# Two graph convolutions and an edge-message graph layer with normalisation

A Trainium2 kernel in raw Bass, and a series of changes to it. Each change is traced through the code, then its result is given.

The kernel runs a chain of blocks over 6250 nodes, held as 49 node blocks of 128 and padded to 13 groups of four. It builds dense adjacency tiles in `adj`, applies two graph convolutions and a normalisation, then forms per-edge messages through one-hot matmuls and sums them per node. In the block after `norm_block("n2", True)`, TensorE, ScalarE and VectorE pass groups through buffers such as `hs`, `hv`, `hw` and `zt`, two slots each, while PSUM tiles hold the matmul results. Counting semaphores order most hand-overs: an instruction that carries `then_inc` adds 1 when it completes, each DMA adds 16, and the consumer waits for a threshold, usually one computed from the group or block number. A flag in `ctl` selects between the tabled path and a serial path over edges.

## The inputs

The reference program's inputs, by name, type and shape:

~~~text
x: float32 [6250, 128]
src: int32 [200000]
dst: int32 [200000]
L0_gnn_W1: float32 [128, 128]
L0_gnn_b1: float32 [128]
L0_gnn_W2: float32 [128, 128]
L0_gnn_b2: float32 [128]
L1_gnn_W_neigh: float32 [128, 128]
L1_gnn_b_neigh: float32 [128]
L1_gnn_W_edge: float32 [128, 256]
L1_gnn_b_edge: float32 [128]
L1_gnn_W_lin: float32 [128, 256]
L1_gnn_b_lin: float32 [128]
~~~

## The kernel

This version passes the check below. Parts that the changes do not touch are left out, as marked.

~~~python
from contextlib import ExitStack
import concourse.bass as bass
from concourse import mybir
P = 128
N_NODES, N_EDGES, D = 6250, 200000, 128
NB = -(-N_NODES // P)
LAST = N_NODES - (NB - 1) * P
G = 4
NG = -(-NB // G)
NBP = NG * G
GC = G * P
CH = 7
NCH = NB // CH
WIN, WC = 36, 9
NWC = WIN // WC
FULL_G = N_EDGES // (P * P)
TAIL = N_EDGES - FULL_G * P * P
TAIL_ROWS, TAIL_EDGES = TAIL // P, TAIL % P
EG = FULL_G + 1
NT = EG * P
PAD_DST = 200 * P
EPS = 1e-5
def gnn(nc, x, src, dst, W1, b1, W2, b2, Wn, bn, We, be, Wl, bl, out):
    f32, bf16, i32, u8 = mybir.dt.float32, mybir.dt.bfloat16, mybir.dt.int32, mybir.dt.uint8
    u16 = mybir.dt.uint16
    f32r = mybir.dt.float32r
    ALU = mybir.AluOpType
    ACT = mybir.ActivationFunctionType
    AX = mybir.AxisListType
    ds = bass.ds
    adj = nc.dram_tensor("adj", (NG, NCH, P, CH, GC), bf16, kind="Internal").ap()
    rows = nc.dram_tensor("slot_rows", (2, NB, NB, P // 2), u16, kind="Internal").ap()
    src1 = src.rearrange("(o e) -> o e", o=1)
    dst1 = dst.rearrange("(o e) -> o e", o=1)
    ctx = ExitStack()
    with ctx:
        def sb(name, shape, dt, c=ctx):
            return c.enter_context(nc.sbuf_tensor(name, shape, dt))
        def ps(name, shape, c):
            return c.enter_context(nc.psum_tensor(name, shape, f32))
        def sem(name):
            return ctx.enter_context(nc.semaphore(name))
        def wait(eng, s, value):
            if not isinstance(value, int) or value > 0:
                eng.wait_ge(s, value)
        xN = sb("xN", [P, NBP, D], f32)
        hT = sb("hT", [P, NBP * P], f32)
        dinvT = sb("dinvT", [P, NBP * P], f32)
        tab = sb("tab", [P, NB, 2, NB], bf16)
# ... lines 50 to 63 left out
        FLAG = 60
# ... lines 65 to 69 left out
        with c0:
# ... lines 71 to 77 left out
            with c1:
# ... lines 79 to 96 left out
                with nc.Block() as block:
# ... lines 98 to 114 left out
                    def _(act):
# ... lines 116 to 124 left out
                        for t, w in enumerate((WnT, Wl1T, Wl2T)):
                            act.wait_ge(s_wt, t + 1)
                            nc.scalar.activation(w[:, :], pW[t][:, 0:D], ACT.Copy).then_inc(s_wtout, 1)
                        act.wait_ge(s_w2, 1)
                        for t, (w, scale) in enumerate(((W12, 1.0), (W22, 2.0), (ber, 1.0))):
# ... lines 130 to 158 left out
                    def _(dve):
# ... lines 160 to 178 left out
                        nc.vector.tensor_reduce(tmax[:, :], blkD[:, :, :], axis=AX.X,
                                                op=ALU.max).then_inc(s_dvec, 1)
                        dve.wait_ge(s_dvec, 8)
                        nc.vector.tensor_scalar(blkS[:, :, :].bitcast(f32), eS[:, :, :], 1.0, None,
# ... lines 183 to 235 left out
            with c1:
# ... lines 237 to 260 left out
                with nc.Block() as block:
                    @block.vector
                    def _(dve):
                        def encode(b, p):
                            t0 = dve.value_load(ctl[0:1, ds(b, 1)], min_val=0, max_val=NT - WIN)
                            wait(dve, q_slot, b - 1)
                            nc.vector.tensor_scalar(kk[p][:, :], keyC[:, ds(t0, WIN)], dbase[:, ds(b, 1)], None,
                                                    ALU.subtract).then_inc(q_kk, 1)
                            dve.wait_ge(q_kk, b + 1)
                            nc.vector.tensor_tensor(oh[p][:, :, :], iotaS[:, :, :],
# ... lines 271 to 299 left out
                        place(0, 0)
                        def two(b):
                            encode(b + 1, 0)
                            place(b, 1)
                            encode(b + 2, 1)
                            place(b + 1, 0)
# ... lines 306 to 314 left out
                        nc.vector.tensor_reduce(stat[:, 1:2], cntB[:, :, :], axis=AX.XY,
                                                op=ALU.max).then_inc(q_stat, 1)
                        dve.wait_ge(q_stat, 2)
                        nc.vector.tensor_scalar(stat[:, 2:3], stat[:, 1:2], float(P), None,
# ... lines 319 to 326 left out
                        def values(b, p):
                            t0 = pool.value_load(ctl[0:1, ds(b, 1)], min_val=0, max_val=NT - WIN)
                            pool.wait_ge(q_oh, b + 1)
                            nc.gpsimd.tensor_tensor(val[p][:, 1], oh[p][:, :, :],
                                                    idD[:, ds(t0, WIN)].unsqueeze(1).to_broadcast([P, NB, WIN]),
                                                    ALU.mult).then_inc(q_vd, 1)
# ... lines 333 to 337 left out
                    def _(pe):
# ... lines 339 to 378 left out
                        fill(0, 0)
                        def two(b):
                            count(b + 1, 0)
                            fill(b, 1)
                            count(b + 2, 1)
                            fill(b + 1, 0)
# ... lines 385 to 391 left out
                    def _(act):
                        def leave(b, p):
                            act.wait_ge(q_bkt, b + 1)
                            nc.scalar.activation(cntB[:, ds(b, 1), :], pB[:, 0:NB].unsqueeze(1),
                                                 ACT.Copy).then_inc(q_bktout, 1)
                            act.wait_ge(q_slot, b + 1)
                            nc.scalar.activation(tab[:, ds(b, 1)].rearrange("p o v s -> p (o v s)"),
                                                 pS[p][:, 0:2 * NB], ACT.Copy).then_inc(q_tab, 1)
                        def row(b, p):
                            act.wait_ge(q_row, b + 1)
                            wait(act, q_rowdma[p], (b - p) * 16)
                            nc.scalar.activation(rowS[p][:, :], pR[0:2 * NB, 0:P], ACT.Copy).then_inc(q_rowout, 1)
                        leave(0, 0)
                        row(0, 0)
                        leave(1, 1)
                        row(1, 1)
                        with act.Fori(1, NB // 2) as i:
                            leave(i * 2, 0)
                            row(i * 2, 0)
                            leave(i * 2 + 1, 1)
                            row(i * 2 + 1, 1)
                        leave(NB - 1, 0)
                        row(NB - 1, 0)
                    @block.sync
                    def _(sp):
                        def save(b, p):
                            sp.wait_ge(q_rowout, b + 1)
                            for v in range(2):
                                sp.dma_start(rows[v][:, ds(b, 1), :].rearrange("s o r -> s (o r)"),
                                             rowS[p][v * NB:(v + 1) * NB, :].bitcast(u16)).then_inc(q_rowdma[p], 16)
                        with sp.Fori(0, NB // 2) as i:
                            save(i * 2, 0)
                            save(i * 2 + 1, 1)
                        save(NB - 1, 0)
                        sp.wait_ge(q_rowdma0, 32 * (NB // 2 + 1))
                        sp.wait_ge(q_rowdma1, 32 * (NB // 2))
        def norm_block(name, add_hT):
            cn = ExitStack()
            with cn:
                st = sb(name + "_st", [P, NBP, 6], f32, cn)
                mv = sb(name + "_mv", [P, NBP, 2], f32, cn)
                std = sb(name + "_std", [P, NBP], f32, cn)
                rstd = sb(name + "_rstd", [P, NBP], f32, cn)
                xn = [sb(f"{name}_xn{i}", [P, G, D], f32, cn) for i in range(2)]
                pN = [ps(f"{name}_p{i}", [P, GC], cn) for i in range(2)]
# ... lines 437 to 439 left out
                with nc.Block() as block:
                    @block.vector
                    def _(dve):
                        if add_hT:
                            def add(g, p):
                                dve.wait_ge(n_ht, g + 1)
                                nc.vector.tensor_tensor(
                                    xN[:, ds(g * G, G), :], xN[:, ds(g * G, G), :],
                                    pH[p][:, :].rearrange("p (k d) -> p k d", d=D), ALU.add).then_inc(n_add, 1)
# ... lines 449 to 457 left out
                        nc.vector.tensor_tensor(mv[:, :, 0], st[:, :, 1], st[:, :, 4], ALU.add).then_inc(n_mv, 1)
                        nc.vector.tensor_tensor(mv[:, :, 1], st[:, :, 1], st[:, :, 4], ALU.subtract).then_inc(n_mv, 1)
                        nc.vector.tensor_tensor(rstd[:, :], st[:, :, 2], st[:, :, 5], ALU.add).then_inc(n_mv, 1)
                        dve.wait_ge(n_mv, 3)
# ... lines 462 to 488 left out
                    def _(pe):
                        if add_hT:
                            def back(g, p):
                                wait(pe, n_add, g - 1)
                                for k in range(G):
                                    last = nc.tensor.transpose(pH[p][:, k * P:(k + 1) * P], hcopy(k, p),
                                                               ident[:, :])
                                last.then_inc(n_ht, 1)
                            def hcopy(k, p):
                                return xn[p][:, k, :]
                            def back_all(g, p):
                                pe.wait_ge(n_out, g + 1)
                                back(g, p)
# ... lines 502 to 507 left out
                        def turn(g, p):
                            pe.wait_ge(n_xn, g + 1)
                            wait(pe, n_out, g - 1 + (NG if add_hT else 0))
                            for k in range(G):
                                last = nc.tensor.transpose(pN[p][:, k * P:(k + 1) * P], xn[p][:, k, :],
                                                           ident[:, :])
                            last.then_inc(n_tr, 1)
# ... lines 515 to 521 left out
                    def _(act):
                        if add_hT:
                            def fetch(g, p):
                                wait(act, n_ht, g - 1)
                                nc.scalar.activation(xn[p][:, :, :].rearrange("p k d -> p (k d)"),
                                                     hT[:, ds(g * GC, GC)], ACT.Copy).then_inc(n_out, 1)
                            fetch(0, 0)
                            fetch(1, 1)
# ... lines 530 to 534 left out
                        nc.scalar.activation(std[:, :], mv[:, :, 1], ACT.Sqrt, bias=epsC[:, 0:1]
                                             ).then_inc(n_std, 1)
                        def leave(g, p):
                            act.wait_ge(n_tr, g + 1)
                            nc.scalar.activation(hT[:, ds(g * GC, GC)], pN[p][:, :], ACT.Relu).then_inc(n_out, 1)
                        with act.Fori(0, NG // 2) as i:
                            leave(i * 2, 0)
# ... lines 542 to 545 left out
        with ca:
# ... lines 547 to 556 left out
            def steps(body):
                def pair(m):
                    for t in range(2 * NCH):
                        body(m * 2 + t // NCH, t % NCH, t % 2, G)
                return pair
            with nc.Block() as block:
# ... lines 563 to 577 left out
                    def degrees(g, cols=GC):
                        dve.wait_ge(a_deg, (g + 1) * NCH)
                        nc.vector.tensor_scalar(dinvT[:, ds(g * GC, cols)], pD[:, 0:cols], 1.0, None,
                                                ALU.add).then_inc(a_dcopy, 1)
# ... lines 582 to 610 left out
                    def invert(g):
                        dve.wait_ge(a_root, g + 1)
                        nc.vector.reciprocal(dinvT[:, ds(g * GC, GC)], sroot[:, :]).then_inc(a_dcopy, 1)
                        dve.drain().then_inc(a_done, 1)
# ... lines 615 to 651 left out
                def _(act):
                    flag = act.value_load(ctl[0:1, FLAG:FLAG + 1], min_val=0, max_val=1)
                    def leave(g, c, p, nj):
                        n = g * NCH + c
                        wait(act, a_dma[p], (n - p) * 8)
                        wait(act, a_deg, n - 1)
                        for i in range(CH):
                            act.wait_ge(a_mm, n * CH + i + 1)
                            nc.scalar.activation(blk[p][:, i, 0:nj * P], pA[i][:, 0:nj * P], ACT.Copy,
                                                 accum_out=cntP[:, ds(g, 1), c * CH + i]).then_inc(a_ev, 1)
# ... lines 662 to 675 left out
                    def save(g, c, p, nj):
                        n = g * NCH + c
                        sp.wait_ge(a_ev, (n + 1) * CH)
                        sp.dma_start(adj[ds(g, 1), c, :, :, 0:nj * P].rearrange("o p i n -> (o p) i n"),
                                     blk[p][:, :, 0:nj * P]).then_inc(a_dma[p], 16)
# ... lines 681 to 689 left out
        def table_block(name, W):
            ct = ExitStack()
            with ct:
# ... lines 693 to 697 left out
                def part(g, k):
                    return gp[:, ds(g * G, G), k, :]
                def rows4(t):
                    return t[:, :].rearrange("p (k d) -> p k d", d=D)
# ... lines 702 to 708 left out
                with nc.Block() as block:
                    @block.vector
                    def _(dve):
                        def load(g, p):
                            wait(dve, t_mm, g - 1)
                            nc.vector.tensor_tensor(hs[p][:, :], hT[:, ds(g * GC, GC)],
                                                    dinvT[:, ds(g * GC, GC)], ALU.mult).then_inc(t_hs, 1)
                        def split(g, p):
# ... lines 717 to 719 left out
                            nc.vector.tensor_tensor(rows4(rem[p]), rows4(pG[p]), part(g, 0),
                                                    ALU.subtract).then_inc(t_rem, 1)
                            dve.wait_ge(t_mid, g + 1)
                            nc.vector.tensor_tensor(part(g, 2), rows4(rem[p]), part(g, 1),
                                                    ALU.subtract).then_inc(t_lo, 1)
                        load(0, 0)
                        load(1, 1)
                        split(0, 0)
                        def two(g):
                            load(g + 1, 0)
                            split(g, 1)
                            load(g + 2, 1)
                            split(g + 1, 0)
# ... lines 733 to 750 left out
                    def _(act):
                        def take(g, p):
                            act.wait_ge(t_mm, g + 1)
                            nc.scalar.activation(part(g, 0), rows4(pG[p]), ACT.Copy).then_inc(t_hi, 1)
                            act.wait_ge(t_rem, g + 1)
                            nc.scalar.activation(part(g, 1), rows4(rem[p]), ACT.Copy).then_inc(t_mid, 1)
                        each(act, take)
        def gcn_block(name, bias):
            cg = ExitStack()
            with cg:
# ... lines 761 to 774 left out
                with nc.Block() as block:
# ... lines 776 to 778 left out
                        def load(g, p, nj):
                            for c in range(NCH):
                                wait(sp, g_chunk, (g - 1) * NCH + c + 1)
                                sp.dma_start(ring[:, c, :, 0:nj * P],
                                             adj[ds(g, 1), c, :, :, 0:nj * P].rearrange("o p i n -> (o p) i n")
                                             ).then_inc(g_in[c], 16)
# ... lines 785 to 798 left out
                        def add(g, p, nj):
                            wait(pe, g_sc, g - 1)
                            for c in range(NCH):
                                pe.wait_ge(g_in[c], g * 16 + 16)
                                for i in range(CH):
                                    for part in range(3):
                                        last = nc.tensor.matmul(
                                            pO[p][:, 0:nj * P], gp[:, c * CH + i, part, :],
                                            ring[:, c, i, 0:nj * P], start=c == 0 and i == 0 and part == 0,
                                            stop=c == NCH - 1 and i == CH - 1 and part == 2,
                                            skip_group_check=True)
                                last.then_inc(g_chunk, 1)
                            own(g, p, nj, False).then_inc(g_mm, 1)
# ... lines 812 to 820 left out
                        def scale(g, p, nj):
                            dve.wait_ge(g_mm, g + 1)
                            wait(dve, g_out, g - 1)
                            nc.vector.tensor_tensor(sc[p][:, 0:nj * P], pO[p][:, 0:nj * P],
                                                    dinvT[:, ds(g * GC, nj * P)], ALU.mult).then_inc(g_sc, 1)
# ... lines 826 to 848 left out
                    def _(act):
                        flag = act.value_load(ctl[0:1, FLAG:FLAG + 1], min_val=0, max_val=1)
                        def leave(g, p, nj):
                            act.wait_ge(g_sc, g + 1)
                            nc.scalar.activation(hT[:, ds(g * GC, nj * P)], sc[p][:, 0:nj * P], ACT.Relu,
                                                 bias=bias[:, 0:1]).then_inc(g_out, 1)
                        with act.If(flag > 0):
                            each(act, leave)
        table_block("t1", W1s)
        gcn_block("g1", b1c)
        table_block("t2", W2s)
        gcn_block("g2", b2c)
        norm_block("n2", True)
        ch = ExitStack()
        with ch:
            cnt1 = sb("cnt1", [P, NBP], f32, ch)
            has = sb("has", [P, NBP], f32, ch)
            rcnt = sb("rcnt", [P, NBP], f32, ch)
            ci = ExitStack()
            with ci:
                hs, hv, hw, zt = ([sb(f"h_{n}{i}", [P, GC], f32, ci) for i in range(2)]
                                  for n in ("hs", "hv", "hw", "zt"))
                pF = [ps(f"h_pf{i}", [P, GC], ci) for i in range(2)]
                pG, pZ = ps("h_pg", [P, GC], ci), ps("h_pz", [P, GC], ci)
                pY = [ps(f"h_py{i}", [P, G, 2, D], ci) for i in range(2)]
                (h_c, h_hs, h_mm, h_y, h_v, h_hi, h_rem, h_mid, h_lo, h_t, h_t2, h_z, h_zz, h_yy, h_w) = (
                    sem("h_" + n) for n in ("c", "hs", "mm", "y", "v", "hi", "rem", "mid", "lo", "t", "t2", "z",
                                            "zz", "yy", "w"))
                def four(t):
                    return t.rearrange("p (k d) -> p k d", d=D)
                with nc.Block() as block:
                    @block.scalar
                    def _(act):
                        def copy(g, p):
                            wait(act, h_mm, g - 1)
                            nc.scalar.activation(hs[p][:, :], hT[:, ds(g * GC, GC)], ACT.Copy).then_inc(h_hs, 1)
                        def bias(g, p):
                            act.wait_ge(h_mm, g + 1)
                            wait(act, h_y, g - 1)
                            nc.scalar.activation(hw[p][:, :], pF[p][:, :], ACT.Identity,
                                                 bias=bnc[:, 0:1]).then_inc(h_t, 1)
                            act.wait_ge(h_v, g + 1)
                            nc.scalar.activation(gp[:, ds(g * G, G), 0, :], four(hv[p][:, :]),
                                                 ACT.Copy).then_inc(h_hi, 1)
                            act.wait_ge(h_t, g + 1)
                            nc.scalar.activation(hT.rearrange("p (n c) -> p n c", c=P)[:, ds(g * G, G), :],
                                                 four(hw[p][:, :]), ACT.Copy).then_inc(h_t2, 1)
                            act.wait_ge(h_rem, g + 1)
                            nc.scalar.activation(gp[:, ds(g * G, G), 1, :], four(hv[p][:, :]),
                                                 ACT.Copy).then_inc(h_mid, 1)
                        copy(0, 0)
                        copy(1, 1)
                        bias(0, 0)
                        def two(g):
                            copy(g + 1, 0)
                            bias(g, 1)
                            copy(g + 2, 1)
                            bias(g + 1, 0)
                        two(1)
                        with act.Fori(1, (NG - 3) // 2) as i:
                            two(i * 2 + 1)
                        copy(NG - 1, 0)
                        bias(NG - 2, 1)
                        bias(NG - 1, 0)
                    @block.tensor
                    def _(pe):
                        def mul(g, p):
                            pe.wait_ge(h_hs, g + 1)
                            wait(pe, h_t, g - 1)
                            wait(pe, h_v, g)
                            wait(pe, h_z, g)
                            nc.tensor.matmul(pF[p][:, :], WnT[:, :], hs[p][:, :], start=True, stop=True)
                            for k in range(G):
                                for o, W in ((pG, WnT), (pZ, Wl1T)):
                                    last = nc.tensor.matmul(o[:, k * D:(k + 1) * D],
                                                            hs[p][:, k * P:(k + 1) * P], W[:, :],
                                                            start=True, stop=True)
                            last.then_inc(h_mm, 1)
                        def through(g, p):
                            pe.wait_ge(h_t, g + 1)
                            wait(pe, h_w, 2 * g - 2)
                            for k in range(G):
                                last = nc.tensor.matmul(pY[p][:, k, :, :], hw[p][:, k * P:(k + 1) * P],
                                                        Wout[:, 0:2, :], start=True, stop=True)
                            last.then_inc(h_y, 1)
                        mul(0, 0)
                        mul(1, 1)
                        through(0, 0)
                        def two(g):
                            mul(g + 1, 0)
                            through(g, 1)
                            mul(g + 2, 1)
                            through(g + 1, 0)
                        two(1)
                        with pe.Fori(1, (NG - 3) // 2) as i:
                            two(i * 2 + 1)
                        mul(NG - 1, 0)
                        through(NG - 2, 1)
                        through(NG - 1, 0)
                    @block.vector
                    def _(dve):
                        nc.vector.memset(cnt1[:, :], 0.0).then_inc(h_c, 1)
                        dve.wait_ge(h_c, 1)
                        nc.vector.tensor_copy(cnt1[:, 0:NB], cntN[:, :]).then_inc(h_c, 1)
                        dve.wait_ge(h_c, 2)
                        nc.vector.tensor_scalar(has[:, :], cnt1[:, :], 1.0, None, ALU.min).then_inc(h_c, 1)
                        dve.wait_ge(h_c, 3)
                        nc.vector.tensor_scalar(cnt1[:, :], cnt1[:, :], 1.0, None, ALU.max).then_inc(h_c, 1)
                        dve.wait_ge(h_c, 4)
                        nc.vector.reciprocal(rcnt[:, :], cnt1[:, :]).then_inc(h_c, 1)
                        dve.wait_ge(h_c, 5)
                        def add(g, p, added):
                            nc.vector.tensor_tensor(xN[:, ds(g * G, G), :], xN[:, ds(g * G, G), :],
                                                    four(zt[p][:, :]), ALU.add).then_inc(added, 1)
                        def first(g, p):
                            dve.wait_ge(h_mm, g + 1)
                            wait(dve, h_mid, g - 1)
                            wait(dve, h_lo, g - 1)
                            nc.vector.tensor_tensor(four(hv[p][:, :]), four(pG[:, :]),
                                                    bnr[:, :].unsqueeze(1).to_broadcast([P, G, D]),
                                                    ALU.add).then_inc(h_v, 1)
                            wait(dve, h_yy, 2 * g - 2)
                            nc.vector.tensor_tensor(four(zt[p][:, :]), four(pZ[:, :]),
                                                    blr[:, :].unsqueeze(1).to_broadcast([P, G, D]),
                                                    ALU.add).then_inc(h_z, 1)
                            dve.wait_ge(h_z, g + 1)
                            add(g, p, h_zz)
                        def second(g, p):
                            dve.wait_ge(h_hi, g + 1)
                            dve.wait_ge(h_v, g + 1)
                            nc.vector.tensor_tensor(four(hv[p][:, :]), four(hv[p][:, :]),
                                                    gp[:, ds(g * G, G), 0, :], ALU.subtract).then_inc(h_rem, 1)
                            dve.wait_ge(h_y, g + 1)
                            for k, f in enumerate((rcnt, has)):
                                if k == 0:
                                    dve.wait_ge(h_zz, g + 1)
                                else:
                                    dve.wait_ge(h_yy, 2 * g + 1)
                                nc.vector.tensor_tensor(four(zt[p][:, :]), pY[p][:, :, k, :],
                                                        f[:, ds(g * G, G)].unsqueeze(2).to_broadcast([P, G, D]),
                                                        ALU.mult).then_inc(h_w, 1)
                                dve.wait_ge(h_w, 2 * g + k + 1)
                                add(g, p, h_yy)
                            dve.wait_ge(h_mid, g + 1)
                            dve.wait_ge(h_rem, g + 1)
                            nc.vector.tensor_tensor(gp[:, ds(g * G, G), 2, :], four(hv[p][:, :]),
                                                    gp[:, ds(g * G, G), 1, :], ALU.subtract).then_inc(h_lo, 1)
                        first(0, 0)
                        def two(g):
                            first(g + 1, 1)
                            second(g, 0)
                            first(g + 2, 0)
                            second(g + 1, 1)
                        two(0)
                        with dve.Fori(1, NG // 2) as i:
                            two(i * 2)
                        second(NG - 1, 0)
            posT = dinvT
            cr = ExitStack()
            with cr:
                COLS = CH * P
                sumT = sb("sumT", [P, NBP * P], f32, cr)
                idr = [sumT[:, :].bitcast(u8)[:, c * 2 * COLS:(c + 1) * 2 * COLS] for c in range(NCH)]
                agg0 = NCH * 2 * COLS // 4
                agg = sumT[:, agg0:agg0 + 2 * D].rearrange("p (v d) -> p v d", v=2)
                dif = sb("dif", [P, 1], f32, cr)
                pick = [sb(f"pick{i}", [P, 2 * COLS], bf16, cr) for i in range(2)]
                put = [sb(f"put{i}", [P, P, CH], f32r, cr) for i in range(2)]
                msg = [sb(f"msg{i}", [P, CH, 2, 2, D], f32r, cr) for i in range(2)]
                nega = [sb(f"nega{i}", [P, 3, D], bf16, cr) for i in range(2)]
                pD = [ps(f"pD{i}", [P, 2 * G, P], cr) for i in range(2)]
                pAg = ps("pAg", [P, 2, D], cr)
                pTr = ps("pTr", [P, 2, P], cr)
                e_in = [sem(f"e_in{c}") for c in range(NCH)]
                e_pick, e_put, e_neg, e_gath, e_hi, e_low, e_sum, e_agg, e_tr, e_out = (
                    sem("e_" + n) for n in ("pick", "put", "neg", "gath", "hi", "low", "sum", "agg", "tr", "out"))
                def each(eng, body):
                    body(0, 0, True, False)
                    body(1, 1, False, False)
                    with eng.Fori(1, NB // 2) as i:
                        body(i * 2, 0, False, False)
                        body(i * 2 + 1, 1, False, False)
                    body(NB - 1, 0, False, True)
                with nc.Block() as block:
                    @block.sync
                    def _(sp):
                        flag = sp.value_load(ctl[0:1, FLAG:FLAG + 1], min_val=0, max_val=1)
                        def load(a):
                            for c in range(NCH):
                                wait(sp, e_pick, (a - 1) * NCH + c + 1)
                                for v in range(2):
                                    sp.dma_start(idr[c][:, v * COLS:(v + 1) * COLS].bitcast(u16),
                                                 rows[v][ds(a, 1), c * CH:(c + 1) * CH, :]
                                                 .rearrange("o b r -> (o b r)").partition_broadcast(P)
                                                 ).then_inc(e_in[c], 16)
                        with sp.If(flag > 0):
                            load(0)
                            with sp.Fori(1, NB) as a:
                                load(a)
                    @block.vector
                    def _(dve):
                        flag = dve.value_load(ctl[0:1, FLAG:FLAG + 1], min_val=0, max_val=1)
                        def one_hot_nodes(a, c, q):
                            p = (q + c) % 2
                            dve.wait_ge(e_in[c], a * 32 + 32)
                            wait(dve, e_gath, a * NCH + c - 1)
                            nc.vector.tensor_scalar(pick[p][:, :], idr[c], idCol[:, 0:1], None,
                                                    ALU.is_equal).then_inc(e_pick, 1)
                        def one_hot_slots(a, c, q):
                            p = (q + c) % 2
                            wait(dve, e_sum, a * NCH + c - 1)
                            nc.vector.tensor_tensor(
                                put[p][:, :, :], iotaN[:, :, :],
                                tab[:, c * CH:(c + 1) * CH, 0, ds(a, 1)].rearrange("p b o -> p (b o)")
                                .unsqueeze(1).to_broadcast([P, P, CH]), ALU.is_equal).then_inc(e_put, 1)
                        def low(a, c, q):
                            p = (q + c) % 2
                            dve.wait_ge(e_hi, (a * NCH + c) * 2 + 1)
                            nc.vector.tensor_tensor(msg[p][:, :, 1, 1, :], pD[p][:, 0:CH, :],
                                                    msg[p][:, :, 0, 1, :].bitcast(f32),
                                                    ALU.subtract).then_inc(e_low, 1)
                            dve.wait_ge(e_hi, (a * NCH + c) * 2 + 2)
                            nc.vector.scalar_tensor_tensor(
                                out=msg[p][:, :, 1, 0, :], in0=pD[p][:, 0:CH, :], scalar=0.0,
                                in1=msg[p][:, :, 0, 0, :].bitcast(f32), op0=ALU.max,
                                op1=ALU.subtract).then_inc(e_low, 1)
                        def block_of(a, q, first, last):
                            def ahead(make, c):
                                if c < NCH:
                                    make(a, c, q)
                                elif not last:
                                    make(a + 1, c - NCH, 1 - q)
                            if first:
                                one_hot_nodes(0, 0, 0)
                                one_hot_nodes(0, 1, 0)
                                one_hot_slots(0, 0, 0)
                            for c in range(NCH):
                                low(a, c, q)
                                ahead(one_hot_nodes, c + 2)
                                ahead(one_hot_slots, c + 1)
                        with dve.If(flag > 0):
                            each(dve, block_of)
                        with dve.Else():
# ... lines 1092 to 1094 left out
                            with dve.Fori(0, N_EDGES) as e:
                                s = dve.value_load(src1[0:1, ds(e, 1)], min_val=0, max_val=N_NODES - 1)
                                d = dve.value_load(dst1[0:1, ds(e, 1)], min_val=0, max_val=N_NODES - 1)
                                nc.vector.tensor_tensor(dif[:, :], hT[:, ds(d, 1)], hT[:, ds(s, 1)],
                                                        ALU.subtract)
                                dve.drain()
# ... lines 1101 to 1107 left out
                    def _(pe):
                        flag = pe.value_load(ctl[0:1, FLAG:FLAG + 1], min_val=0, max_val=1)
                        def gather(a, c, q):
                            p = (q + c) % 2
                            pe.wait_ge(e_pick, a * NCH + c + 1)
                            wait(pe, e_low, (a * NCH + c - 1) * 2)
                            if c == 0:
                                pe.wait_ge(e_neg, a + 1)
# ... lines 1116 to 1124 left out
                        def total(a, c, q):
                            p = (q + c) % 2
                            pe.wait_ge(e_put, a * NCH + c + 1)
                            pe.wait_ge(e_hi, (a * NCH + c + 1) * 2)
                            pe.wait_ge(e_low, (a * NCH + c + 1) * 2)
                            if c == 0:
                                wait(pe, e_agg, a)
# ... lines 1132 to 1138 left out
                        def turn(a):
                            pe.wait_ge(e_agg, a + 1)
                            wait(pe, e_out, a * 2)
                            for v in range(2):
                                last = nc.tensor.transpose(pTr[:, v, :], agg[:, v, :], ident[:, :])
                            last.then_inc(e_tr, 1)
                        def block_of(a, q, first, last):
                            if first:
                                gather(0, 0, 0)
                            for c in range(NCH):
                                if c + 1 < NCH:
                                    gather(a, c + 1, q)
                                elif not last:
                                    gather(a + 1, 0, 1 - q)
                                total(a, c, q)
                                if c == 1 and not first:
                                    turn(a - 1)
                            if last:
                                turn(a)
# ... lines 1158 to 1160 left out
                    def _(act):
                        flag = act.value_load(ctl[0:1, FLAG:FLAG + 1], min_val=0, max_val=1)
                        def negate(a, q):
                            wait(act, e_sum, (a - 1) * NCH)
                            nc.scalar.activation(nega[q][:, :, :], gp[:, ds(a, 1), :, :].rearrange(
                                "p o t d -> p (o t) d"), ACT.Copy, scale=-1.0).then_inc(e_neg, 1)
                        def first_parts(a, c, q):
                            p = (q + c) % 2
                            act.wait_ge(e_gath, a * NCH + c + 1)
                            wait(act, e_sum, a * NCH + c - 1)
                            nc.scalar.activation(msg[p][:, :, 0, 1, :], pD[p][:, 0:CH, :],
                                                 ACT.Copy).then_inc(e_hi, 1)
                            act.wait_ge(e_hi, (a * NCH + c) * 2 + 1)
                            nc.scalar.activation(msg[p][:, :, 0, 0, :], msg[p][:, :, 0, 1, :].bitcast(f32),
                                                 ACT.Relu).then_inc(e_hi, 1)
                        def sums(a):
                            act.wait_ge(e_sum, (a + 1) * NCH)
                            wait(act, e_tr, a)
                            nc.scalar.activation(agg[:, :, :], pAg[:, :, :], ACT.Copy).then_inc(e_agg, 1)
                        def save(a):
                            act.wait_ge(e_tr, a + 1)
                            nc.scalar.activation(posT[:, ds(a * P, P)], pTr[:, 0, :], ACT.Copy).then_inc(e_out, 1)
                            nc.scalar.activation(hT[:, ds(a * P, P)], pTr[:, 1, :], ACT.Copy).then_inc(e_out, 1)
                        def block_of(a, q, first, last):
                            if first:
                                negate(0, 0)
                            for c in range(NCH):
                                first_parts(a, c, q)
                                if c == 0 and not first:
                                    sums(a - 1)
                                if c == 2 and not first:
                                    save(a - 1)
                                if c == 3 and not last:
                                    negate(a + 1, 1 - q)
                            if last:
                                sums(a)
                                save(a)
# ... lines 1198 to 1206 left out
            def each(eng, body):
                body(0, 0)
                body(1, 1)
                with eng.Fori(1, NB // 2) as i:
                    body(i * 2, 0)
                    body(i * 2 + 1, 1)
                body(NB - 1, 0)
            with nc.Block() as block:
                @block.scalar
                def _(act):
                    def load(b, p):
                        wait(act, f_mm, b - 1)
                        for k, t in enumerate((posT, hT)):
                            last = nc.scalar.activation(hb[p][:, k, :], t[:, ds(b * P, P)], ACT.Copy)
                        last.then_inc(f_in, 1)
                    each(act, load)
                @block.tensor
                def _(pe):
                    def mul(b, p):
                        pe.wait_ge(f_in, b + 1)
                        wait(pe, f_u2, b - 1)
                        nc.tensor.matmul(pO[p][:, 0:D], hb[p][:, 0, :], W22[:, :], start=True, stop=False)
                        nc.tensor.matmul(pO[p][:, 0:D], hb[p][:, 1, :], WD[:, :], start=False,
                                         stop=True).then_inc(f_mm, 1)
                    each(pe, mul)
                @block.vector
                def _(dve):
                    def leave(b, p):
                        dve.wait_ge(f_mm, b + 1)
                        wait(dve, f_u3, b - 1)
                        nc.vector.scalar_tensor_tensor(out=u2[p][:, :], in0=ber[:, :], scalar=cntN[:, ds(b, 1)],
                                                       in1=pO[p][:, 0:D], op0=ALU.mult,
                                                       op1=ALU.add).then_inc(f_u2, 1)
                        dve.wait_ge(f_u2, b + 1)
                        wait(dve, f_dma[p], (b - p) * 8)
                        nc.vector.scalar_tensor_tensor(out=u3[p][:, :], in0=u2[p][:, :], scalar=rcnt[:, ds(b, 1)],
                                                       in1=xN[:, ds(b, 1), :].rearrange("p o d -> p (o d)"),
                                                       op0=ALU.mult, op1=ALU.add).then_inc(f_u3, 1)
# ... lines 1245 to 1247 left out
                    def save(b, p, n=P):
                        sp.wait_ge(f_u3, b + 1)
                        sp.dma_start(out[ds(b * P, n), :], u3[p][0:n, :]).then_inc(f_dma[p], 16)
# ... lines 1251 to 1256 left out
_NAMES = ("x", "src", "dst", "L0_gnn_W1", "L0_gnn_b1", "L0_gnn_W2", "L0_gnn_b2", "L1_gnn_W_neigh",
          "L1_gnn_b_neigh", "L1_gnn_W_edge", "L1_gnn_b_edge", "L1_gnn_W_lin", "L1_gnn_b_lin")
def kernel(**inputs):
# ... lines 1260 to 1264 left out
    for name in _NAMES:
        a = np.ascontiguousarray(inputs[name])
        arrays["in_" + name] = a
        args.append(nc.dram_tensor("in_" + name, a.shape, mybir.dt.from_np(a.dtype), kind="ExternalInput").ap())
    out = nc.dram_tensor("out", (N_NODES, D), mybir.dt.float32, kind="ExternalOutput").ap()
# ... lines 1270 to 1273 left out
~~~

## The check

Each version is built for the chip and then run in the instruction-level simulator with its race detector on. The run must end, and the outputs must be finite and agree with the reference within bounds. A version can fail by a data race (a PSUM bank conflict among them), a semaphore race, a deadlock, NaN or inf, wrong values, a read of memory that it has not written, or a refusal by the build. The simulator fills memory that was never written with NaN and refuses most reads of bytes that still belong to an earlier tile.

## Change 1, to the kernel above

~~~diff
--- before.py
+++ after.py
@@ -967,7 +967,7 @@
                             nc.vector.tensor_tensor(four(hv[p][:, :]), four(pG[:, :]),
                                                     bnr[:, :].unsqueeze(1).to_broadcast([P, G, D]),
                                                     ALU.add).then_inc(h_v, 1)
-                            wait(dve, h_yy, 2 * g - 2)
+                            wait(dve, h_zz, 3 * g - 3)
                             nc.vector.tensor_tensor(four(zt[p][:, :]), four(pZ[:, :]),
                                                     blr[:, :].unsqueeze(1).to_broadcast([P, G, D]),
                                                     ALU.add).then_inc(h_z, 1)
~~~

The change makes `first(g, p)` wait on `h_zz` for `3 * g - 3`, in place of `h_yy` for `2 * g - 2`, before it writes `zt[p]`. Two things are to be checked: whether every read of `zt[p]` by the `add` calls of group `g - 2` has finished before that write, and whether the increments that `add` gives `h_zz` before `first(g, p)` reach `3 * g - 3`.

`add(g, p, added)` reads `zt[p]` and raises whichever semaphore it is handed. `first(g, p)` calls it once with `h_zz`, and `second(g, p)` calls it twice with `h_yy`. At `g = 2` the buffer is `zt[0]`, which three `add` calls of group 0 read. The threshold `3 * g - 3` is 3, yet only one of those three reads is counted in `h_zz`, so the new wait does not count the two reads in `second(0, 0)`.

DVE issues `first(0, 0)`, `first(1, 1)`, `second(0, 0)`, then `first(2, 0)`. For groups 0 and 1 the thresholds are -3 and 0, which `wait` drops. When `first(2, 0)` reaches the wait, `h_zz` has one increment from each of the two earlier `first` calls: 2 of the 3 needed. The next increment comes from `add(g, p, h_zz)` further down the same call, behind the wait on the same engine.

DVE therefore waits for itself. `second(1, 1)` follows it and never raises `h_rem` to 2, so ACT stops in `bias(1, 1)` at `act.wait_ge(h_rem, g + 1)`, and the block cannot end.

Verdict: it deadlocks.

Result: the version deadlocked.

~~~text
DeadlockException: Deadlock detected!
simulate(): machine quiescent with 9 timeline(s) still parked — deadlock:
  Core 0: DVE waits for an instruction of its own.
  The program has branches, so an instruction said to be still to come may never run.
  Core 0: DVE is stuck at I-10484 (TensorTensor, kernel.py:971): h_zz (Sem210) is 2 and must be >= 3. DVE I-10486 (TensorTensor, kernel.py:961) would add 1, but comes 1 instruction after this wait, on the same engine; 2 more instructions would add to it.
  Core 0: SP is stuck at I-10680 (EventSemaphore, just before kernel.py:1035): barrier_Pool_Activation_PE_DVE_SP_release (Sem97) is 0 and must be >= 1. PL I-10683 (EventSemaphore) would add 4, but comes 1 instruction after I-10682, where PL is stuck; 2 more instructions would add to it.
[cut]
~~~

## Change 2, to the kernel above

This one passes the check and is taken as given; a later change starts from it.

~~~diff
--- before.py
+++ after.py
@@ -891,8 +891,7 @@
                             nc.scalar.activation(gp[:, ds(g * G, G), 0, :], four(hv[p][:, :]),
                                                  ACT.Copy).then_inc(h_hi, 1)
                             act.wait_ge(h_t, g + 1)
-                            nc.scalar.activation(hT.rearrange("p (n c) -> p n c", c=P)[:, ds(g * G, G), :],
-                                                 four(hw[p][:, :]), ACT.Copy).then_inc(h_t2, 1)
+                            nc.scalar.activation(hT[:, ds(g * GC, GC)], hw[p][:, :], ACT.Copy).then_inc(h_t2, 1)
                             act.wait_ge(h_rem, g + 1)
                             nc.scalar.activation(gp[:, ds(g * G, G), 1, :], four(hv[p][:, :]),
                                                  ACT.Copy).then_inc(h_mid, 1)
~~~

## Change 3, on top of change 2

~~~diff
--- before.py
+++ after.py
@@ -22,14 +22,13 @@
 EPS = 1e-5
 def gnn(nc, x, src, dst, W1, b1, W2, b2, Wn, bn, We, be, Wl, bl, out):
     f32, bf16, i32, u8 = mybir.dt.float32, mybir.dt.bfloat16, mybir.dt.int32, mybir.dt.uint8
-    u16 = mybir.dt.uint16
     f32r = mybir.dt.float32r
     ALU = mybir.AluOpType
     ACT = mybir.ActivationFunctionType
     AX = mybir.AxisListType
     ds = bass.ds
     adj = nc.dram_tensor("adj", (NG, NCH, P, CH, GC), bf16, kind="Internal").ap()
-    rows = nc.dram_tensor("slot_rows", (2, NB, NB, P // 2), u16, kind="Internal").ap()
+    rows = nc.dram_tensor("slot_rows", (2, NB, NB, P), u8, kind="Internal").ap()
     src1 = src.rearrange("(o e) -> o e", o=1)
     dst1 = dst.rearrange("(o e) -> o e", o=1)
     ctx = ExitStack()
@@ -418,7 +417,7 @@
                             sp.wait_ge(q_rowout, b + 1)
                             for v in range(2):
                                 sp.dma_start(rows[v][:, ds(b, 1), :].rearrange("s o r -> s (o r)"),
-                                             rowS[p][v * NB:(v + 1) * NB, :].bitcast(u16)).then_inc(q_rowdma[p], 16)
+                                             rowS[p][v * NB:(v + 1) * NB, :]).then_inc(q_rowdma[p], 16)
                         with sp.Fori(0, NB // 2) as i:
                             save(i * 2, 0)
                             save(i * 2 + 1, 1)
@@ -871,9 +870,9 @@
                 pF = [ps(f"h_pf{i}", [P, GC], ci) for i in range(2)]
                 pG, pZ = ps("h_pg", [P, GC], ci), ps("h_pz", [P, GC], ci)
                 pY = [ps(f"h_py{i}", [P, G, 2, D], ci) for i in range(2)]
-                (h_c, h_hs, h_mm, h_y, h_v, h_hi, h_rem, h_mid, h_lo, h_t, h_t2, h_z, h_zz, h_yy, h_w) = (
+                (h_c, h_hs, h_mm, h_y, h_v, h_hi, h_rem, h_mid, h_lo, h_t, h_t2, h_z, h_zz, h_w) = (
                     sem("h_" + n) for n in ("c", "hs", "mm", "y", "v", "hi", "rem", "mid", "lo", "t", "t2", "z",
-                                            "zz", "yy", "w"))
+                                            "zz", "w"))
                 def four(t):
                     return t.rearrange("p (k d) -> p k d", d=D)
                 with nc.Block() as block:
@@ -956,52 +955,44 @@
                         dve.wait_ge(h_c, 4)
                         nc.vector.reciprocal(rcnt[:, :], cnt1[:, :]).then_inc(h_c, 1)
                         dve.wait_ge(h_c, 5)
-                        def add(g, p, added):
+                        def add(g, p):
                             nc.vector.tensor_tensor(xN[:, ds(g * G, G), :], xN[:, ds(g * G, G), :],
-                                                    four(zt[p][:, :]), ALU.add).then_inc(added, 1)
-                        def first(g, p):
+                                                    four(zt[p][:, :]), ALU.add).then_inc(h_zz, 1)
+                        def leave(g, p):
                             dve.wait_ge(h_mm, g + 1)
                             wait(dve, h_mid, g - 1)
                             wait(dve, h_lo, g - 1)
                             nc.vector.tensor_tensor(four(hv[p][:, :]), four(pG[:, :]),
                                                     bnr[:, :].unsqueeze(1).to_broadcast([P, G, D]),
                                                     ALU.add).then_inc(h_v, 1)
-                            wait(dve, h_yy, 2 * g - 2)
+                            wait(dve, h_zz, 3 * g - 3)
                             nc.vector.tensor_tensor(four(zt[p][:, :]), four(pZ[:, :]),
                                                     blr[:, :].unsqueeze(1).to_broadcast([P, G, D]),
                                                     ALU.add).then_inc(h_z, 1)
                             dve.wait_ge(h_z, g + 1)
-                            add(g, p, h_zz)
-                        def second(g, p):
+                            add(g, p)
                             dve.wait_ge(h_hi, g + 1)
                             dve.wait_ge(h_v, g + 1)
                             nc.vector.tensor_tensor(four(hv[p][:, :]), four(hv[p][:, :]),
                                                     gp[:, ds(g * G, G), 0, :], ALU.subtract).then_inc(h_rem, 1)
                             dve.wait_ge(h_y, g + 1)
                             for k, f in enumerate((rcnt, has)):
-                                if k == 0:
-                                    dve.wait_ge(h_zz, g + 1)
-                                else:
-                                    dve.wait_ge(h_yy, 2 * g + 1)
+                                dve.wait_ge(h_zz, 3 * g + k + 1)
                                 nc.vector.tensor_tensor(four(zt[p][:, :]), pY[p][:, :, k, :],
                                                         f[:, ds(g * G, G)].unsqueeze(2).to_broadcast([P, G, D]),
                                                         ALU.mult).then_inc(h_w, 1)
                                 dve.wait_ge(h_w, 2 * g + k + 1)
-                                add(g, p, h_yy)
+                                add(g, p)
                             dve.wait_ge(h_mid, g + 1)
                             dve.wait_ge(h_rem, g + 1)
                             nc.vector.tensor_tensor(gp[:, ds(g * G, G), 2, :], four(hv[p][:, :]),
                                                     gp[:, ds(g * G, G), 1, :], ALU.subtract).then_inc(h_lo, 1)
-                        first(0, 0)
-                        def two(g):
-                            first(g + 1, 1)
-                            second(g, 0)
-                            first(g + 2, 0)
-                            second(g + 1, 1)
-                        two(0)
+                        leave(0, 0)
+                        leave(1, 1)
                         with dve.Fori(1, NG // 2) as i:
-                            two(i * 2)
-                        second(NG - 1, 0)
+                            leave(i * 2, 0)
+                            leave(i * 2 + 1, 1)
+                        leave(NG - 1, 0)
             posT = dinvT
             cr = ExitStack()
             with cr:
@@ -1036,7 +1027,7 @@
                             for c in range(NCH):
                                 wait(sp, e_pick, (a - 1) * NCH + c + 1)
                                 for v in range(2):
-                                    sp.dma_start(idr[c][:, v * COLS:(v + 1) * COLS].bitcast(u16),
+                                    sp.dma_start(idr[c][:, v * COLS:(v + 1) * COLS],
                                                  rows[v][ds(a, 1), c * CH:(c + 1) * CH, :]
                                                  .rearrange("o b r -> (o b r)").partition_broadcast(P)
                                                  ).then_inc(e_in[c], 16)
~~~

The change moves `rows` and its DMAs to `u8`, merges `first` and `second` into `leave`, and folds `h_yy` into `h_zz`. Two things are to be checked: whether `leave(g, p)` can have its waits on `h_hi`, `h_y` and `h_mid` met while `mul(g + 1)` waits on `h_v` and `h_z`, and whether each `h_zz` threshold covers the adds that its `zt[p]` write must follow.

PE issues `mul(g + 1)` ahead of `through(g)`. `mul(g + 1)` needs `h_v` and `h_z` at `g + 1`, and `leave(g, p)` raises both before it waits on `h_hi` or `h_y`. Its other needs are `h_t` at `g`, from `bias(g - 1)`, and `copy(g + 1)`, which ACT issues before `bias(g)`. Once `mul(g + 1)` has passed, `through(g)` needs `h_t` at `g + 1` from `bias(g)` and `h_w` at `2g - 2` from finished groups, and gives `h_y`. `bias(g)` gives `h_hi` after `h_v`, and `h_mid` after `h_rem`, which `leave(g, p)` raises before waiting on `h_mid`. No circle forms.

Each `leave` calls `add` three times, so `3g` adds precede group `g`. Waiting for `3 * g - 3` covers all three reads of `zt[p]` in group `g - 2`. The waits for `3g + 1` and `3g + 2` each equal the adds issued so far, so the last read of `zt[p]` has ended before each overwrite. The same waits order the three updates of the `xN` slice.

For the DMAs, 64 `u16` become 128 `u8` per row, and seven rows fill the 896 bytes of an `idr[c]` half, as before.

Verdict: it passes the check.

Result: the version passed the check.

## Change 4, on top of change 3

~~~diff
--- before.py
+++ after.py
@@ -1053,15 +1053,12 @@
                                 .unsqueeze(1).to_broadcast([P, P, CH]), ALU.is_equal).then_inc(e_put, 1)
                         def low(a, c, q):
                             p = (q + c) % 2
-                            dve.wait_ge(e_hi, (a * NCH + c) * 2 + 1)
-                            nc.vector.tensor_tensor(msg[p][:, :, 1, 1, :], pD[p][:, 0:CH, :],
-                                                    msg[p][:, :, 0, 1, :].bitcast(f32),
-                                                    ALU.subtract).then_inc(e_low, 1)
-                            dve.wait_ge(e_hi, (a * NCH + c) * 2 + 2)
-                            nc.vector.scalar_tensor_tensor(
-                                out=msg[p][:, :, 1, 0, :], in0=pD[p][:, 0:CH, :], scalar=0.0,
-                                in1=msg[p][:, :, 0, 0, :].bitcast(f32), op0=ALU.max,
-                                op1=ALU.subtract).then_inc(e_low, 1)
+                            for v, floor in ((1, -3e38), (0, 0.0)):
+                                dve.wait_ge(e_hi, (a * NCH + c) * 2 + 2 - v)
+                                nc.vector.scalar_tensor_tensor(
+                                    out=msg[p][:, :, 1, v, :], in0=pD[p][:, 0:CH, :], scalar=floor,
+                                    in1=msg[p][:, :, 0, v, :].bitcast(f32), op0=ALU.max,
+                                    op1=ALU.subtract).then_inc(e_low, 1)
                         def block_of(a, q, first, last):
                             def ahead(make, c):
                                 if c < NCH:
~~~

The change rewrites both subtractions in `low` as one loop of `scalar_tensor_tensor`, with a floor of `-3e38` where there was a plain `tensor_tensor`. Two things are to be checked: whether `max` with `-3e38` leaves every value of `pD[p]` unchanged, and whether each `v` waits for the `e_hi` count that marks `msg[p][:, :, 0, v, :]` as written.

`pD[p]` holds fp32 values in PSUM, and the lowest finite fp32 is about -3.4e38. Among numbers, the `max` with -3e38 thus alters only elements below -3e38. The messages come from `gp`, whose parts split `hv`, the sum of `pG` and `bnr`. `pG` is the product with `WnT` of the features that `norm_block("n2", True)` leaves in `hT`; reaching -3e38 from normalised features takes weights near 1e36. For ordinary values `max` returns `pD[p]` exactly, and the subtraction of `msg[p][:, :, 0, 1, :]` is the one the plain `tensor_tensor` made. Only `in0` lies in PSUM.

`first_parts` raises `e_hi` twice per chunk: the Copy into `msg[p][:, :, 0, 1, :]` brings it to `2n + 1` with `n = a * NCH + c`, and the Relu into `msg[p][:, :, 0, 0, :]` brings it to `2n + 2`. The loop waits for `2n + 2 - v`, which is `2n + 1` for `v = 1` and `2n + 2` for `v = 0`, so each operand is written first.

The Relu reads `msg[p]`, so after `2n + 1` ACT is done with `pD[p]` for this chunk. `e_low` still rises by two per call.

Verdict: it passes the check.

Result: the version passed the check.
